# A change to a kernel

A Trainium2 kernel in raw Bass. Each change is traced through the code before it is run; then its result is given, and at the end why.

## The inputs

The reference program's inputs, by name, type and shape:

~~~text
x: float32 [8, 128, 256]
ctx_2048: float32 [8, 128, 256]
mask_BxSxS2_ff0: float32 [8, 128, 128]
mask_BxS2_bk0: bool [8, 128]
g_xattn: float32 [4]
g_ffn: float32 [4]
L0_xattn_ssm_kernel: float32 [16, 256]
L0_xattn_D: float32 [16]
L0_ffn_router_w: float32 [32, 256]
L0_ffn_e_bias: float32 [32]
L0_ffn_W_gate: float32 [32, 256, 128]
L0_ffn_W_up: float32 [32, 256, 128]
L0_ffn_W_down: float32 [32, 128, 256]
L0_ffn_shared_gate: float32 [256, 256]
L0_ffn_shared_up: float32 [256, 256]
L0_ffn_shared_down: float32 [256, 256]
L1_xattn_Wq: float32 [256, 256]
L1_xattn_bq: float32 [256]
L1_xattn_Wkv: float32 [256, 512]
L1_xattn_bkv: float32 [512]
L1_xattn_Wp: float32 [256, 256]
L1_xattn_bp: float32 [256]
L1_ffn_router_w: float32 [16, 256]
L1_ffn_router_bias: float32 [16]
L1_ffn_Wu: float32 [16, 256, 128]
L1_ffn_Wg: float32 [16, 256, 128]
L1_ffn_Wd: float32 [16, 128, 256]
L1_ffn_Su: float32 [1, 256, 256]
L1_ffn_Sg: float32 [1, 256, 256]
L1_ffn_Sd: float32 [1, 256, 256]
L2_xattn_Wq: float32 [256, 256]
L2_xattn_bq: float32 [256]
L2_xattn_Wk: float32 [256, 256]
L2_xattn_bk: float32 [256]
L2_xattn_Wv: float32 [256, 256]
L2_xattn_bv: float32 [256]
L2_ffn_gate_w: float32 [1024, 256]
L2_ffn_gate_b: float32 [1024]
L2_ffn_val_w: float32 [1024, 256]
L2_ffn_val_b: float32 [1024]
L2_ffn_out_w: float32 [256, 1024]
L2_ffn_out_b: float32 [256]
L3_ffn_Wg: float32 [256, 8]
L3_ffn_w1: float32 [8, 256, 1024]
L3_ffn_w2: float32 [8, 1024, 256]
~~~

## The kernel

This version passes the check below. Parts that the changes do not touch are left out, as marked.

~~~python
from contextlib import ExitStack
import concourse.bass as bass
from concourse import mybir
P = 128
NT = 8
T = P * NT
D = 256
DC = D // P
LN_EPS = 1e-5
MAGIC = 12582912.0
F32 = mybir.dt.float32
BF16 = mybir.dt.bfloat16
F16 = mybir.dt.float16
I32 = mybir.dt.int32
U8 = mybir.dt.uint8
ALU = mybir.AluOpType
# ... lines 17 to 22 stand in the diff
    def mark(self, ins):
        self.n += 1
        return ins.then_inc(self.sem, 1)
    def wait(self):
        self.eng.wait_ge(self.sem, self.n)
    def step(self, ins):
        self.mark(ins)
        self.wait()
def build(nc, A, out):
    ctx = ExitStack()
    sems = {}
    def sem(name):
        if name not in sems:
            sems[name] = ctx.enter_context(nc.semaphore(name))
        return sems[name]
    def sb(name, shape, dt=F32):
        return ctx.enter_context(nc.sbuf_tensor(name, shape, dt))
    with ctx:
        psum = ctx.enter_context(nc.psum_tensor("psum", [P, 8 * 512], F32))
        bank = [psum[:, i * 512:(i + 1) * 512] for i in range(8)]
        x = sb("x", [P, NT, D])
        xn = sb("xn", [P, NT, D])
# ... lines 45 to 47 left out
        ident = sb("ident", [P, P])
# ... lines 49 to 51 left out
        onesb = sb("onesb", [P, P], BF16)
        gates = sb("gates", [P, 8])
        tg = sb("tg", [P, 8])
        stats = sb("stats", [P, NT, 6])
        mv = sb("mv", [P, NT, 2])
        std = sb("std", [P, NT])
# ... lines 58 to 65 stand in the diff
            def f32(self, *shape):
                n = 1
                for s in shape:
                    n *= s
                v = self.buf[:, self.at:self.at + n]
                self.at += n
                assert self.at <= self.size, self.at
                return shaped(v, shape)
            def bf16(self, *shape):
                n = 1
                for s in shape:
                    n *= s
                words = (n + 1) // 2
                v = self.buf[:, self.at:self.at + words].bitcast(BF16)
                self.at += words
                assert self.at <= self.size, self.at
                return shaped(v, shape)
            def f16(self, *shape):
                v = self.bf16(*shape)
                return v.bitcast(F16)
# ... lines 86 to 91 left out
        def bcast(ap, axis, n):
            dims = [list(d) for d in ap.ap]
            dims.insert(axis, [0, n])
            return bass.AP(tensor=ap.tensor, offset=ap.offset, ap=dims)
# ... lines 96 to 102 left out
        def tile_stats(seq, tiles):
            merge_stats(seq)
            for t in tiles:
                seq.mark(nc.vector.bn_stats(stats[:, t, :], x[:, t, :]))
            unmerged.extend(tiles)
# ... lines 108 to 180 left out
        def l0x_gpsimd(pool):
# ... lines 182 to 198 left out
            for h in range(H0):
                if h >= KVS:
                    pool.wait_ge(sem("conv_done"), h - KVS + 1)
                for c in range(DC):
                    rows = cTr[:, c, :].rearrange("p (b s) -> p b s", b=NT)[:, :, h * HD0:(h + 1) * HD0]
# ... lines 204 to 234 left out
        def l0x_vector(dve, seq):
            ln_vector(dve, seq, 0)
            dve.wait_ge(sem("xnT_ready"), 4)
            for h in range(H0):
# ... lines 239 to 248 left out
                nc.vector.tensor_reduce(
                    z.rearrange("p c (b s) -> p (c b) s", b=NT)[:, :, h * HD0:(h + 1) * HD0],
                    prod[:, s].rearrange("p c (b j i) -> p (c b) j i", b=NT, j=HD0),
                    AX.X, ALU.add).then_inc(sem("z_ready"), 1)
            dve.wait_ge(sem("tg_ready"), 1)
            for t in range(0, NT, 2):
# ... lines 255 to 258 left out
                seq.mark(nc.vector.scalar_tensor_tensor(x[:, t:t + 2, :].rearrange("p a d -> p (a d)"),
                                                        bank[4 + t // 2][:], tg[:, 0:1],
                                                        x[:, t:t + 2, :].rearrange("p a d -> p (a d)"),
# ... lines 262 to 267 stand in the diff
                self.name, self.E, self.K, self.C, self.gate = name, E, K, C, gate
                self.slots = E * C
                self.y_done = 16 * stores
                self.before = earlier.totals() if earlier else {}
# ... lines 272 to 274 left out
                self.x_dram = nc.dram_tensor(f"{name}_x_dram", [self.slots + K * T, D], F32)
                self.y_dram = nc.dram_tensor(f"{name}_y_dram", [self.slots, D], F32)
# ... lines 277 to 295 left out
                self.idx_from = sb(f"{name}_idx_from", [P, NT, K], I32)
            def sem(self, what):
                return sem(f"moe_{what}")
            def wait(self, eng, what, n):
# ... lines 300 to 306 stand in the diff
                sp.wait_ge(sem("small_consts"), 1)
                sp.dma_start(self.x_dram[0:self.slots, :].rearrange("(g p) d -> p g d", p=P),
                             bcast(zeros[:], 1, self.blocks)).then_inc(self.sem("cleared"), 16)
            def constants(self, pool):
                nc.gpsimd.iota(self.code_base[:], pattern=[[-self.C, self.E]], base=int(self.BIG), channel_multiplier=0,
                               allow_small_or_imprecise_dtypes=True).then_inc(self.sem("consts"), 1)
                nc.gpsimd.iota(self.spare[:], pattern=[[P, NT], [T, self.K]], base=self.slots, channel_multiplier=1,
                               allow_small_or_imprecise_dtypes=True).then_inc(self.sem("consts"), 1)
            def positions_tensor(self, pe, ps):
                E = self.E
                self.wait(pe, "sel_ready", 1)
                pe.wait_ge(sem("small_consts"), 2)
# ... lines 319 to 323 left out
                last.then_inc(self.sem("pos_ready"), 1)
            def slots_vector(self, dve, seq, ps):
                E, K = self.E, self.K
                pos = ps[:, 0:NT * E].rearrange("p (t e) -> p t e", t=NT)
# ... lines 328 to 341 left out
                nc.vector.tensor_tensor(self.idx_to[:], self.idx_f, self.spare[:], ALU.add).then_inc(self.sem("idx_ready"), 1)
                nc.vector.tensor_tensor(self.idx_from[:], self.slot, self.kept, ALU.mult).then_inc(self.sem("idx_ready"), 1)
# ... lines 344 to 354 left out
                            in_=xn[:, t, :], in_offset=None).then_inc(self.sem("scattered"), 16)
            def load_rows_sync(self, sp):
                self.wait(sp, "scattered", 16 * NT * self.K)
                rows = self.x_dram[0:self.slots, :].rearrange("(g p) d -> p g d", p=P)
                for n in range(3):
                    some = slice(self.part * n, min(self.part * (n + 1), self.blocks))
# ... lines 361 to 371 left out
                        last.then_inc(self.sem("rowsT_blocks"), 1)
# ... lines 373 to 380 left out
                        nc.scalar.copy(self.rowsT[:, c, g0 * P:g0 * P + w], bank[2 + n % 2][:, 0:w]).then_inc(self.sem("rowsT_ready"), 1)
# ... lines 382 to 406 left out
                                                       x[:, t, :], ALU.mult, ALU.add).then_inc(self.sem("added"), 1)
# ... lines 408 to 412 left out
        class Dense:
            def __init__(self, name, n, gate, w, loaded, hid, scratch, scale=None, earlier=0, ends=False):
                self.name, self.n, self.gate, self.w, self.loaded = name, n, gate, w, loaded
                self.hid, self.scratch, self.scale, self.earlier = hid, scratch, scale, earlier
                self.ends = ends
            def sem(self, what):
                return sem(f"dense_{what}")
            def wait(self, eng, what, n):
                per_chunk = 4 if what in ("down_done", "x_added") else 2
                eng.wait_ge(self.sem(what), n + per_chunk * self.earlier)
            def up_tensor(self, pe, m):
                w = self.w(m)
                self.loaded(pe, m)
                for half in range(2):
                    u = 2 * m + half
                    if u >= 2:
                        self.wait(pe, "h_ready", u - 1)
                    for j in range(2):
                        for c in range(DC):
                            last = nc.tensor.matmul(bank[2 * half + j][:], w[:, (j * DC + c) * P:(j * DC + c + 1) * P],
                                                    xnT[:, c, half * 512:(half + 1) * 512], start=(c == 0), stop=(c == DC - 1))
                    last.then_inc(self.sem("up_done"), 1)
            def down_tensor(self, pe, m):
                w = self.w(m)
                for half in range(2):
                    self.wait(pe, "h_ready", 2 * m + half + 1)
                    for t2 in range(2):
                        v = 4 * m + 2 * half + t2
                        if v >= 4:
                            self.wait(pe, "x_added", v - 3)
                        for i in range(2):
                            t = half * 4 + t2 * 2 + i
                            last = nc.tensor.matmul(bank[4 + v % 4][:, i * D:(i + 1) * D], self.hid[:, m % 2, t * P:(t + 1) * P],
                                                    w[:, 2 * DC * P:2 * DC * P + D], start=True, stop=True)
                        last.then_inc(self.sem("down_done"), 1)
            def tensor(self, pe):
                for m in range(self.n + 1):
                    if m < self.n:
                        self.up_tensor(pe, m)
                    if m:
                        self.down_tensor(pe, m - 1)
            def scalar(self, act):
                for m in range(self.n):
                    for half in range(2):
                        u = 2 * m + half
                        self.wait(act, "up_done", u + 1)
                        if u >= 2:
                            self.wait(act, "h_ready", u - 1)
                        nc.scalar.activation(self.scratch[:, half, :], bank[2 * half][:], ACT.Silu).then_inc(self.sem("silu_done"), 1)
            def vector(self, dve, seq):
                def up(m):
                    for half in range(2):
                        u = 2 * m + half
                        self.wait(dve, "silu_done", u + 1)
                        if m >= 2:
                            self.wait(dve, "down_done", 4 * (m - 2) + 2 * half + 2)
                        nc.vector.tensor_tensor(self.hid[:, m % 2, half * 512:(half + 1) * 512], self.scratch[:, half, :],
                                                bank[2 * half + 1][:], ALU.mult).then_inc(self.sem("h_ready"), 1)
                def down(m):
                    for v in range(4 * m, 4 * m + 4):
# ... lines 473 to 483 left out
                                                           ALU.mult, ALU.add).then_inc(self.sem("x_added"), 1)
                        else:
                            for i in range(2):
                                ins = nc.vector.scalar_tensor_tensor(x[:, t + i, :], bank[4 + v % 4][:, i * D:(i + 1) * D],
# ... lines 488 to 491 left out
                            ins.then_inc(self.sem("x_added"), 1)
# ... lines 493 to 500 left out
        zeros = sb("zeros", [P, D])
# ... lines 502 to 505 left out
        before = sb("before", [P, P], BF16)
# ... lines 507 to 509 left out
        E0, K0, C0, NG0, TOPG = 32, 4, 40, 8, 3
        GE = E0 // NG0
        r = Region(arena, ARENA)
        moe0 = Moe("moe0", E0, K0, C0, 4, r.f32(E0 * C0 // P, D), r, 4)
# ... lines 514 to 528 left out
        exp_s = r.f32(2, P)
        exp_h = r.f32(2, P)
        exp_hT = r.f32(2, C0)
        y0 = r.f32(E0, D)
        RING0 = 8
# ... lines 534 to 537 left out
        def l0f_sync(sp):
            sp.dma_start(rw0[:], A["l0_router"].rearrange("(c p) e -> p c e", p=P)).then_inc(sem("small_loaded"), 16)
            sp.dma_start(ebias[:], A["l0_ebias"].rearrange("(o n) -> o n", o=1).to_broadcast([P, E0])).then_inc(sem("small_loaded"), 16)
            sp.dma_start(SH0[:], A["l0_shared"].rearrange("m p n -> p m n")).then_inc(sem("small_loaded"), 16)
            moe0.clear_rows(sp)
            for s in range(RING0):
                sp.dma_start(w0[:, s, :], A["l0_experts"][s]).then_inc(sem(f"ring_loaded{s}"), 16)
        def l0f_sync2(sp):
# ... lines 546 to 552 stand in the diff
            nc.gpsimd.memset(zeros[:], 0.0).then_inc(sem("small_consts"), 1)
            nc.gpsimd.affine_select(out=before[:], in_=onesb[:], compare_op=ALU.is_ge, fill=0.0, base=-1,
                                    pattern=[[1, P]], channel_multiplier=-1).then_inc(sem("small_consts"), 1)
            moe0.constants(pool)
            nc.gpsimd.memset(bp2[:], 0.0).then_inc(sem("small_consts"), 1)
            nc.gpsimd.memset(bv4[:], 0.0).then_inc(sem("small_consts"), 1)
            nc.gpsimd.memset(onesf[:], 1.0).then_inc(sem("small_consts"), 1)
            pool.wait_ge(sem("small_consts"), 5)
            nc.gpsimd.affine_select(out=first_row[:], in_=onesf[:], compare_op=ALU.is_ge, fill=0.0, base=0,
                                    pattern=[[0, P]], channel_multiplier=-1).then_inc(sem("small_consts"), 1)
# ... lines 563 to 565 left out
        def l0f_tensor(pe):
# ... lines 567 to 575 left out
            moe0.wait(pe, "idx_ready", 2)
            shared0.tensor(pe)
            l1x_values_tensor(pe)
            moe0.rows_tensor(pe)
            with pe.Fori(0, E0 // RING0) as it:
                def up(s):
                    e = it * RING0 + s
# ... lines 583 to 607 stand in the diff
                    if 1 <= s <= RING0:
# ... lines 609 to 615 stand in the diff
            nc.scalar.activation(scores0.rearrange("p t e -> p (t e)"), bank[4][:, 0:NT * E0], ACT.Sigmoid).then_inc(sem("scores0_ready"), 1)
            shared0.scalar(act)
            l1x_values_scalar(act)
            moe0.rows_scalar(act)
            with act.Fori(0, E0 // RING0) as it:
# ... lines 621 to 635 stand in the diff
            ln_vector(dve, seq, 1)
            dve.wait_ge(sem("scores0_ready"), 1)
            dve.wait_ge(sem("small_loaded"), 16 * 3)
            seq.mark(nc.vector.memset(gval[:, :, NG0:2 * NG0], NONE))
# ... lines 640 to 642 left out
            hi1, lo1, hi2, lo2, top, mid, low, second = gtmp
# ... lines 644 to 658 left out
            nc.vector.tensor_copy(moe0.selb, moe0.sel).then_inc(moe0.sem("sel_ready"), 1)
# ... lines 660 to 668 left out
            moe0.wait(dve, "rowsT_ready", (moe0.blocks + 3) // 4 * DC)
            with dve.Fori(0, E0 // RING0) as it:
                def slots(s):
                    nc.vector.tensor_copy(exp_x[:, s % 4], moe0.rowsT[:, :, bass.ds((it * RING0 + s) * C0, C0)]).then_inc(sem("exp_x_ready"), 1)
                slots(0)
                slots(1)
                for s in range(RING0 + 1):
                    e = it * RING0 + s
# ... lines 677 to 692 stand in the diff
                seq.mark(nc.vector.max(top8[:, t, :], val[:, t, 0:n]))
            seq.wait()
            seq.step(nc.vector.memset(top8[:, :, k:8], NONE))
            for t in range(NT):
# ... lines 697 to 702 stand in the diff
        wq2 = sb("wq2", [P, DC, D])
        wkv2 = sb("wkv2", [P, DC, 2 * D])
# ... lines 705 to 722 left out
        rv.at = RING0 * 768
# ... lines 724 to 735 left out
        r.at = overlay
        SRING2, ESLOTS2, RSLOTS2 = 3, 3, 5
        LAG2, TURN_LAG2, COPY_LAG2 = 6, 4, 3
        HALF_BASE = 1024.0
# ... lines 740 to 746 stand in the diff
        def turned_by_tensor(n):
# ... lines 748 to 754 left out
        def l1x_sync(sp):
            sp.wait_ge(sem("small_consts"), 4)
# ... lines 757 to 765 left out
        def l1x_gpsimd(pool):
            nc.gpsimd.memset(minus_base[:], -HALF_BASE).then_inc(sem("small_consts"), 1)
            nc.gpsimd.memset(identh[:], 0.0).then_inc(sem("small_consts"), 1)
# ... lines 769 to 774 stand in the diff
            nc.gpsimd.memset(qz2_words[ROWS:P, 0], 0.0).then_inc(sem("pads2_ready"), 1)
# ... lines 776 to 797 left out
                sp.wait_ge(sem("values2_done"), n - RSLOTS2 + 1)
# ... lines 799 to 875 left out
                last.then_inc(sem("values2_done"), 1)
            U = H2 * NT
            pe.wait_ge(sem("small_consts"), 9)
# ... lines 879 to 886 left out
            pe.wait_ge(sem("small_consts"), 6)
# ... lines 888 to 895 left out
                    last.then_inc(sem("proj2_done"), 1)
# ... lines 897 to 932 left out
                    act.wait_ge(sem("values2_done"), n - RSLOTS2 + 1)
# ... lines 934 to 954 left out
        def take2(dve, seq, j, dst, first, n, banks=4):
# ... lines 956 to 1020 left out
                dve.wait_ge(sem("values2_done"), GH2 * NT * (g + 1))
# ... lines 1022 to 1038 left out
                dve.wait_ge(sem("proj2_done"), b + 1)
# ... lines 1040 to 1044 left out
        def small_softmax_vector(dve, seq, n, E, ps, shifted, probs, mx, total):
# ... lines 1046 to 1048 left out
            nc.vector.tensor_tensor(shifted, lg, bcast(mx, 2, E), ALU.subtract).then_inc(sem("router_shifted"), 1)
# ... lines 1050 to 1056 left out
        def router_tensor(pe, E, w, ps):
            for t in range(NT):
                for c in range(DC):
# ... lines 1060 to 1069 stand in the diff
        total3 = r.f32(NT)
# ... lines 1071 to 1134 stand in the diff
        r = Region(arena, ARENA)
        r.at = 19 * 1024
# ... lines 1137 to 1159 left out
        class Attention:
            def __init__(self, name, gate, q, k, v, earlier):
                self.name, self.gate, self.q, self.k, self.v, self.earlier = name, gate, q, k, v, earlier
            def sem(self, what):
                return sem(f"attn_{what}")
            def wait(self, eng, what, n):
                per_run = NT if what in ("p_ready", "out_done") else 2
                eng.wait_ge(self.sem(what), n + per_run * self.earlier)
# ... lines 1168 to 1183 left out
            def scalar(self, act):
                for b in range(NT):
                    self.wait(act, "nmax_ready", b // 4 + 1)
                    nc.scalar.activation(p4[:, b, :], s4[:, b, :], ACT.Exp, bias=nmax4[:, b:b + 1],
                                         accum_out=sum4[:, b:b + 1]).then_inc(self.sem("p_ready"), 1)
                for i in range(2):
                    self.wait(act, "p_blocks", i + 1)
                    nc.scalar.copy(pT4[:, 4 * i:4 * i + 4, :].rearrange("p b q -> p (b q)"), bank[6 + i]).then_inc(self.sem("pT_ready"), 1)
            def vector(self, dve, seq, mask, offset=None, valid=None):
# ... lines 1193 to 1205 left out
                for b in range(NT):
# ... lines 1207 to 1210 left out
                    seq.mark(nc.vector.scalar_tensor_tensor(x[:, b, :], bank[b // 2][:, b % 2 * D:(b % 2 + 1) * D], coef4[:, b:b + 1],
                                                            x[:, b, :], ALU.mult, ALU.add))
                seq.wait()
                tile_stats(seq, (NT - 2, NT - 1))
# ... lines 1215 to 1221 stand in the diff
                             (bv4[0:1, :], A["l2_bv"].rearrange("(o n) -> o n", o=1))):
                sp.dma_start(dst, src).then_inc(sem("l2x_loaded"), 16)
        def l2x_sync2(sp):
            shared0.wait(sp, "down_done", 8)
            for j, name in enumerate(("l2_wq", "l2_wk", "l2_wv")):
                sp.dma_start(wx4[:, j], A[name].rearrange("(c p) n -> p c n", p=P)).then_inc(sem("l2x_loaded"), 16)
        L2X_LOADS = 16 * 8
        def l2x_tensor(pe):
# ... lines 1230 to 1239 left out
            for t in range(NT):
                if t % 2 == 0:
                    pe.wait_ge(sem("qk4_ready"), t // 2 + 1)
                ps = bank[t // 2][:, t % 2 * D:(t % 2 + 1) * D]
# ... lines 1244 to 1270 left out
        NW = DC * HID
# ... lines 1272 to 1276 left out
        r.at = 14 * 1024
# ... lines 1278 to 1289 left out
        r.at = 10 * 1024
# ... lines 1291 to 1314 left out
        def split3(seq, part, left, src):
# ... lines 1316 to 1319 left out
            return nc.vector.tensor_copy(part(2), left)
        def bias5_vector(dve, seq):
            dve.wait_ge(sem("l2f_bias_loaded"), 32)
            seq.mark(nc.vector.memset(invT5, 0.0))
# ... lines 1324 to 1331 stand in the diff
        def wabs_scalar(act):
# ... lines 1333 to 1336 left out
                nc.scalar.activation(wjunk5, w5[:, j, :], ACT.Abs, accum_out=wabs5[:, j:j + 1]).then_inc(sem("wabs_done"), 1)
# ... lines 1338 to 1344 stand in the diff
            for j in range(3):
                seq.mark(nc.vector.tensor_scalar(w5[:, j, :], w5[:, j, :], igam5[:, j:j + 1], 1.0, ALU.mult, ALU.min))
# ... lines 1347 to 1350 left out
            for j in range(3):
                nc.vector.tensor_scalar(w5q[:, j, :], w5[:, j, :], MAGIC, None, ALU.subtract).then_inc(sem("w5q_ready"), 1)
        def l2f_tensor(pe):
# ... lines 1354 to 1366 left out
            def up(t):
# ... lines 1368 to 1386 left out
            def down(t):
                pe.wait_ge(sem("hqT5_ready"), t + 1)
                if t == 0:
                    pe.wait_ge(sem("w5q_ready"), 3)
                if t >= 2:
                    pe.wait_ge(sem("y5_ready"), t - 1)
                for c in range(HC):
                    last = nc.tensor.matmul(bank[6 + t % 2][:, 0:D], hqT5[:, t % 2, c * P:(c + 1) * P],
                                            w5q[:, 2, c * D:(c + 1) * D], start=(c == 0), stop=(c == HC - 1))
                last.then_inc(sem("down5_done"), 1)
# ... lines 1397 to 1426 left out
        def gam_vector(dve, seq):
            dve.wait_ge(sem("wsum_done"), 1)
            seq.step(nc.vector.tensor_scalar(gam5[:], bank[0][:, 0:3], 1.0 / (D * HID), 1e-5, ALU.mult, ALU.max))
            nc.vector.reciprocal(igam5[:], gam5[:]).then_inc(sem("gam5_ready"), 1)
# ... lines 1431 to 1504 left out
        E7, K7, C7, FF7 = 8, 2, 320, 1024
        FC7 = FF7 // P
        JT7 = [(0, P), (P, P), (2 * P, C7 - 2 * P)]
        rw7 = sb("rw7", [P, DC, E7])
# ... lines 1509 to 1515 stand in the diff
        total7 = r.f32(NT)
        val7 = r.f32(NT, E7 + 8)
        top7 = r.f32(NT, 8)
        rep7 = r.f32(NT, E7 + 8)
        h7 = r.f32(2, FC7, C7)
        y7 = r.f32(2, 3, D)
        def l3f_sync(sp):
            sp.wait_ge(sem("small_loaded"), 16 * 5)
            sp.dma_start(rw7[:], A["l3_router"].rearrange("(c p) e -> p c e", p=P)).then_inc(sem("small_loaded"), 16)
# ... lines 1525 to 1578 left out
            nc.vector.tensor_copy(moe7.selb, moe7.sel).then_inc(moe7.sem("sel_ready"), 1)
# ... lines 1580 to 1594 left out
        def l3f_gpsimd2(pool):
# ... lines 1596 to 1604 left out
            for i in range(2):
                pool.wait_ge(sem(f"y7_stored{i}"), 32 * (E7 // 2))
# ... lines 1607 to 1609 left out
        def _(sp):
# ... lines 1611 to 1613 left out
            l0f_sync2(sp)
# ... lines 1615 to 1624 stand in the diff
                tiles = slice(half * NT // 2, (half + 1) * NT // 2)
# ... lines 1626 to 1629 left out
        def _(pool):
            l0x_gpsimd(pool)
            l0f_gpsimd(pool)
# ... lines 1633 to 1638 stand in the diff
        @block.scalar
# ... lines 1640 to 1717 left out
~~~

## The check

Each version is built for the chip and then run in the instruction-level simulator with its race detector on. The run must end, and the outputs must be finite and agree with the reference within bounds. A version can fail by a data race, a semaphore race, a deadlock, NaN or inf, wrong values, a read of memory that it has not written, or a refusal by the build. The simulator fills memory that was never written with NaN and refuses most reads of bytes that still belong to an earlier tile.

## Change 1, to the kernel above

~~~diff
--- before.py
+++ after.py
@@ -17,6 +17,7 @@
 ACT = mybir.ActivationFunctionType
 AX = mybir.AxisListType
 ARENA = 25 * 1024
+WRING = 10 * 1024
 class Chain:
     def __init__(self, eng, sem):
         self.eng, self.sem, self.n = eng, sem, 0
@@ -58,8 +59,9 @@
         rstd = sb("rstd", [P, NT])
         newt = sb("newt", [P, NT])
         var_eps = sb("var_eps", [P, NT])
-        arena = sb("arena", [P, ARENA])
-        wring = sb("wring", [P, 10 * 1024])
+        both = sb("both", [P, ARENA + WRING])
+        arena = both[:, 0:ARENA]
+        wring = both[:, ARENA:ARENA + WRING]
         class Region:
             def __init__(self, buf, size):
                 self.buf, self.at, self.size = buf, 0, size
@@ -262,6 +264,8 @@
                                                         ALU.mult, ALU.add))
             seq.wait()
             tile_stats(seq, (NT - 2, NT - 1))
+        def added_up(before, **counts):
+            return {what: before.get(what, 0) + n for what, n in counts.items()}
         class Moe:
             BIG = 8192.0
             def __init__(self, name, E, K, C, gate, rows_buf, r, stores, earlier=None):
@@ -300,7 +304,7 @@
                 eng.wait_ge(self.sem(what), n + self.before.get(what, 0))
             def totals(self):
                 groups = (self.blocks + 3) // 4 * DC
-                return dict(consts=2, sel_ready=1, pos_ready=1, idx_ready=2, cleared=16, scattered=16 * NT * self.K,
+                return added_up(self.before, consts=2, sel_ready=1, pos_ready=1, idx_ready=2, cleared=16, scattered=16 * NT * self.K,
                             rowsT_blocks=groups, rowsT_ready=groups, y_stored=self.y_done, added=NT * self.K,
                             **{f"part{n}_loaded": 16 for n in range(3)}, **{f"gathered{n}": 16 * (NT * self.K // 8) for n in range(8)})
             def clear_rows(self, sp):
@@ -546,7 +550,7 @@
             moe0.load_rows_sync(sp)
             with sp.Fori(1, E0 // RING0) as it:
                 for s in range(RING0):
-                    sp.wait_ge(sem("w0_used"), (it - 1) * RING0 + s + 1)
+                    sp.wait_ge(sem("block_down_done"), (it - 1) * RING0 + s + 1)
                     sp.dma_start(w0[:, s, :], A["l0_experts"][bass.ds(it * RING0 + s, 1)].rearrange("o p n -> p (o n)"))\
                       .then_inc(sem(f"ring_loaded{s}"), 16)
         def l0f_gpsimd(pool):
@@ -583,25 +587,25 @@
                     pe.wait_ge(sem(f"ring_loaded{s}"), (it + 1) * 16)
                     pe.wait_ge(sem("exp_x_ready"), e + 1)
                     if s >= 2:
-                        pe.wait_ge(sem("h0_ready"), e - 1)
+                        pe.wait_ge(sem("block_h_ready"), e - 1)
                     w = w0[:, s, 0:2 * DC * P].rearrange("p (j c n) -> p j c n", j=2, c=DC)
                     for c in range(DC):
                         last = nc.tensor.matmul(bank[s % 2][0:C0, 0:2 * P].rearrange("p (j n) -> p j n", j=2), exp_x[:, s % 4, c, :],
                                                 w[:, :, c, :], start=(c == 0), stop=(c == DC - 1))
-                    last.then_inc(sem("up0_done"), 1)
+                    last.then_inc(sem("block_up_done"), 1)
                 def turn(s):
                     e = it * RING0 + s
-                    pe.wait_ge(sem("h0_ready"), e + 1)
+                    pe.wait_ge(sem("block_h_ready"), e + 1)
                     if s >= 2:
-                        pe.wait_ge(sem("hT0_ready"), e - 1)
-                    nc.tensor.transpose(bank[4 + s % 2][:, 0:P], exp_h[:, s % 2, :], ident[:]).then_inc(sem("h0_turned"), 1)
+                        pe.wait_ge(sem("block_hT_ready"), e - 1)
+                    nc.tensor.transpose(bank[4 + s % 2][:, 0:P], exp_h[:, s % 2, :], ident[:]).then_inc(sem("block_h_turned"), 1)
                 def down(s):
                     e = it * RING0 + s
-                    pe.wait_ge(sem("hT0_ready"), e + 1)
+                    pe.wait_ge(sem("block_hT_ready"), e + 1)
                     if s >= 2:
-                        pe.wait_ge(sem("y0_ready"), e - 1)
+                        pe.wait_ge(sem("block_y_ready"), e - 1)
                     nc.tensor.matmul(bank[2 + s % 2][0:C0, 0:D], exp_hT[:, s % 2, :], w0[:, s, 2 * DC * P:2 * DC * P + D],
-                                     start=True, stop=True).then_inc(sem("w0_used"), 1)
+                                     start=True, stop=True).then_inc(sem("block_down_done"), 1)
                 for s in range(RING0 + 2):
                     if s < RING0:
                         up(s)
@@ -609,7 +613,7 @@
                         turn(s - 1)
                     if s >= 2:
                         down(s - 2)
-                pe.wait_ge(sem("y0_ready"), it * RING0 + RING0)
+                pe.wait_ge(sem("block_y_ready"), it * RING0 + RING0)
         def l0f_scalar(act):
             ln_scalar(act, 1)
             act.wait_ge(sem("router0_done"), 1)
@@ -621,15 +625,15 @@
                 for s in range(RING0 + 2):
                     e = it * RING0 + s
                     if s < RING0:
-                        act.wait_ge(sem("up0_done"), e + 1)
+                        act.wait_ge(sem("block_up_done"), e + 1)
                         if s >= 2:
-                            act.wait_ge(sem("h0_ready"), e - 1)
-                        nc.scalar.activation(exp_s[0:C0, s % 2, :], bank[s % 2][0:C0, 0:P], ACT.Silu).then_inc(sem("silu0_done"), 1)
+                            act.wait_ge(sem("block_h_ready"), e - 1)
+                        nc.scalar.activation(exp_s[0:C0, s % 2, :], bank[s % 2][0:C0, 0:P], ACT.Silu).then_inc(sem("block_silu_done"), 1)
                     if s >= 2:
-                        act.wait_ge(sem("w0_used"), e - 1)
+                        act.wait_ge(sem("block_down_done"), e - 1)
                         nc.scalar.copy(y0[0:C0, bass.ds(e - 2, 1), :].rearrange("p o d -> p (o d)"), bank[2 + s % 2][0:C0, 0:D])\
-                          .then_inc(sem("y0_ready"), 1)
-                act.wait_ge(sem("y0_ready"), it * RING0 + RING0)
+                          .then_inc(sem("block_y_ready"), 1)
+                act.wait_ge(sem("block_y_ready"), it * RING0 + RING0)
                 act.dma_start(moe0.y_dram[bass.ds(it * RING0 * C0, RING0 * C0), :].rearrange("(e c) d -> c e d", c=C0),
                               y0[0:C0, bass.ds(it * RING0, RING0), :]).then_inc(moe0.sem("y_stored"), 16)
         def l0f_vector(dve, seq):
@@ -677,16 +681,16 @@
                     if s + 2 < RING0:
                         slots(s + 2)
                     if s < RING0:
-                        dve.wait_ge(sem("silu0_done"), e + 1)
+                        dve.wait_ge(sem("block_silu_done"), e + 1)
                         if s >= 2:
-                            dve.wait_ge(sem("h0_turned"), e - 1)
+                            dve.wait_ge(sem("block_h_turned"), e - 1)
                         nc.vector.tensor_tensor(exp_h[0:C0, s % 2, :], exp_s[0:C0, s % 2, :], bank[s % 2][0:C0, P:2 * P], ALU.mult)\
-                          .then_inc(sem("h0_ready"), 1)
+                          .then_inc(sem("block_h_ready"), 1)
                     if s:
-                        dve.wait_ge(sem("h0_turned"), e)
+                        dve.wait_ge(sem("block_h_turned"), e)
                         if s >= 3:
-                            dve.wait_ge(sem("w0_used"), e - 2)
-                        nc.vector.tensor_copy(exp_hT[:, (s - 1) % 2, :], bank[4 + (s - 1) % 2][:, 0:C0]).then_inc(sem("hT0_ready"), 1)
+                            dve.wait_ge(sem("block_down_done"), e - 2)
+                        nc.vector.tensor_copy(exp_hT[:, (s - 1) % 2, :], bank[4 + (s - 1) % 2][:, 0:C0]).then_inc(sem("block_hT_ready"), 1)
             combine0_vector(dve, seq)
         def top_mask(seq, val, top8, rep, n, k, mask):
             for t in range(NT):
@@ -697,6 +701,8 @@
                 seq.mark(nc.vector.match_replace(rep[:, t, :], top8[:, t, :], val[:, t, :], TAKEN))
             seq.wait()
             seq.step(nc.vector.tensor_scalar(mask, rep[:, :, 0:n], TAKEN, None, ALU.is_equal))
+        NB3 = 31
+        block_no = sb("block_no", [1, NB3])
         H2, HD2 = 16, 16
         ROWS = 64
         LN255 = 5.541263545158426
@@ -740,7 +746,7 @@
         e2 = r.f32(ESLOTS2, T)
         r2 = [r.f16(T) for _ in range(RSLOTS2)]
         rT2 = [r.f16(T) for _ in range(RSLOTS2)]
-        o2 = r.f32(NT, D)
+        o2 = xn[:]
         oT2 = Region(arena, ARENA).f32(DC, T)
         def bf(i):
             return bank[i].bitcast(BF16)
@@ -769,6 +775,8 @@
             pool.wait_ge(sem("small_consts"), 8)
             nc.gpsimd.affine_select(out=identh[:], in_=identh[:], compare_op=ALU.not_equal, fill=1.0, base=0,
                                     pattern=[[-1, P]], channel_multiplier=1).then_inc(sem("small_consts"), 1)
+            nc.gpsimd.iota(block_no[:], pattern=[[1, NB3]], base=0, channel_multiplier=0,
+                           allow_small_or_imprecise_dtypes=True).then_inc(sem("small_consts"), 1)
             moe0.wait(pool, "added", NT * K0)
             nc.gpsimd.memset(qa2.rearrange("p t h r -> p (t h) r")[:, :, 3 * HD2:ROWS], 0.0).then_inc(sem("pads2_ready"), 1)
             pool.wait_ge(sem("pads2_ready"), 1)
@@ -1060,10 +1068,17 @@
                     last = nc.tensor.matmul(ps[:, t * E:(t + 1) * E], xnT[:, c, t * P:(t + 1) * P], w[:, c, :],
                                             start=(c == 0), stop=(c == DC - 1))
             last.then_inc(sem("router_logits"), 1)
-        E3, N3 = 16, 18
+        E3, K3, WN3 = 16, 2, 768
         rw3 = sb("rw3", [P, DC, E3])
         rbias3 = sb("rbias3", [P, E3])
-        r = Region(arena, ARENA)
+        W3_AT = ARENA + 13 * WN3 - E3 * WN3
+        w3 = both[:, W3_AT:W3_AT + E3 * WN3]
+        r = Region(arena, W3_AT)
+        rows3 = r.f32(NB3, D)
+        at = r.at
+        y3 = r.f32(NB3, D)
+        hid3 = arena[:, at:at + 2 * T].rearrange("p (m n) -> p m n", m=2)
+        scr3 = arena[:, at + 2 * T:at + 2 * T + 1024].rearrange("p (m n) -> p m n", m=2)
         probs3 = r.f32(NT, E3)
         shifted3 = r.f32(NT, E3)
         mx3 = r.f32(NT)
@@ -1071,64 +1086,234 @@
         val3 = r.f32(NT, E3 + 8)
         top3 = r.f32(NT, 8)
         rep3 = r.f32(NT, E3 + 8)
-        mix3 = r.f32(NT, E3)
-        hid3 = r.f32(2, T)
-        scr3 = r.f32(2, 512)
-        W3 = 10 * 1024 // 768
-        w3_at = [(RING0 + s) % W3 for s in range(W3)]
-        def w3(m):
-            a = w3_at[m % W3] * 768
-            return wring[:, a:a + 768]
-        def loaded3(pe, m):
-            slot = w3_at[m % W3]
-            pe.wait_ge(sem(f"ring_loaded{slot}"), 16 * (m // W3 + 1 + (E0 // RING0 if slot < RING0 else 0)))
-        def scale3(m, t):
-            return mix3[:, t, m:m + 1] if m < E3 else tg[:, 5:6]
-        dense3 = Dense("dense3", N3, 5, w3, loaded3, hid3, scr3, scale=scale3, earlier=2, ends=True)
+        sel3 = r.f32(NT, E3)
+        selb3 = r.bf16(NT, E3)
+        weight3 = r.f32(NT, E3)
+        code3 = r.f32(NT, E3)
+        code3_8 = r.f32(NT, 8)
+        kcode3 = r.f32(NT, K3)
+        match3 = r.f32(NT, K3, E3)
+        kweight3 = r.f32(NT, K3)
+        scan3 = r.f32(2, 8 + E3)
+        base3 = r.f32(E3)
+        ended3 = r.f32(NB3, E3)
+        owner3 = r.f32(NB3)
+        sh3 = r.f32(2, WN3)
+        xT3 = r.f32(4, DC, P)
+        s3 = r.f32(2, P)
+        h3 = r.f32(2, P)
+        hT3 = r.f32(2, P)
+        idx3 = sb("idx3", [P, NT, K3], I32)
+        w3_offset = sb("w3_offset", [1, NB3], I32)
+        def shared3_loaded(pe, m):
+            pe.wait_ge(sem("shared3_loaded"), 32)
+        shared3 = Dense("shared3", 2, 5, lambda m: sh3[:, m, :], shared3_loaded, hid3, scr3, earlier=2)
+        class Grouped:
+            PARTS = ((0, 3), (3, 15), (15, NB3))
+            def __init__(self, earlier):
+                self.before = earlier.totals()
+                self.x_dram = nc.dram_tensor("grouped_x_dram", [NB3 * P, D], F32)
+                self.y_dram = nc.dram_tensor("grouped_y_dram", [NB3 * P, D], F32)
+            def sem(self, what):
+                return sem(f"moe_{what}")
+            def wait(self, eng, what, n):
+                eng.wait_ge(self.sem(what), n + self.before.get(what, 0))
+            def totals(self):
+                return added_up(self.before, consts=0, sel_ready=1, pos_ready=1, idx_ready=1, cleared=16 * 16, scattered=16 * NT * K3,
+                                rowsT_blocks=NB3, rowsT_ready=NB3, y_stored=16 * NB3, added=NT * K3,
+                                **{f"part{n}_loaded": 16 for n in range(3)}, **{f"gathered{n}": 16 * (NT * K3 // 8) for n in range(8)})
+        moe3 = Grouped(moe0)
+        def block_wait(eng, what, n):
+            eng.wait_ge(sem(f"block_{what}"), E0 + n)
         def l1f_sync(sp):
             sp.wait_ge(sem("small_loaded"), 16 * 3)
             sp.dma_start(rw3[:], A["l1_router"].rearrange("(c p) e -> p c e", p=P)).then_inc(sem("small_loaded"), 16)
             sp.dma_start(rbias3[:], A["l1_rbias"].rearrange("(o n) -> o n", o=1).to_broadcast([P, E3])).then_inc(sem("small_loaded"), 16)
-        def l1f_weights_sync(sp, m):
-            sp.dma_start(w3(m), A["l1_experts"][m]).then_inc(sem(f"ring_loaded{w3_at[m % W3]}"), 16)
         def l1f_sync2(sp):
             sp.wait_ge(sem("v2_blocks"), 2)
             sp.wait_ge(sem("qkT2_blocks"), H2 // 2)
+            rows = moe3.x_dram.rearrange("(g p) d -> p g d", p=P)
             for n in range(H2 * NT):
                 if not turned_by_tensor(n):
                     l1x_turn_sync(sp, n)
-                if n % 8 == 7 and n // 8 < W3:
-                    l1f_weights_sync(sp, n // 8)
-            for m in range(W3, N3):
-                dense3.wait(sp, "down_done", 4 * (m - W3) + 4)
-                l1f_weights_sync(sp, m)
+                if n % 8 == 3:
+                    some = slice(n // 8 * 2, min(n // 8 * 2 + 2, NB3))
+                    sp.dma_start(rows[:, some, :], bcast(zeros[:], 1, some.stop - some.start)).then_inc(moe3.sem("cleared"), 16)
+                if n % 8 == 7:
+                    sp.dma_start(w3[:, n // 8 * WN3:(n // 8 + 1) * WN3], A["l1_experts"][n // 8]).then_inc(sem("w3_loaded"), 16)
+            sp.wait_ge(sem("values2_done"), H2 * NT)
+            for m in range(2):
+                sp.dma_start(sh3[:, m, :], A["l1_experts"][E3 + m]).then_inc(sem("shared3_loaded"), 16)
+            moe3.wait(sp, "scattered", 16 * NT * K3)
+            for n, (lo, hi) in enumerate(moe3.PARTS):
+                sp.dma_start(rows3[:, lo:hi, :], rows[:, lo:hi, :]).then_inc(moe3.sem(f"part{n}_loaded"), 16)
+            for b in range(NB3):
+                block_wait(sp, "y_ready", b + 1)
+                sp.dma_start(moe3.y_dram[b * P:(b + 1) * P, :], y3[:, b, :]).then_inc(moe3.sem("y_stored"), 16)
         def l1f_tensor(pe):
             ln_tensor(pe, 3)
             pe.wait_ge(sem("xnT_ready"), 16)
             pe.wait_ge(sem("small_loaded"), 16 * 5)
             router_tensor(pe, E3, rw3, bank[6])
-            dense3.tensor(pe)
+            shared3.up_tensor(pe, 0)
+            ps = bank[5]
+            moe3.wait(pe, "sel_ready", 1)
+            nc.tensor.matmul(ps[:, 0:NT * E3], before[:], selb3.rearrange("p t e -> p (t e)"),
+                             start=True, stop=False, skip_group_check=True)
+            for j in range(NT):
+                last = nc.tensor.matmul(ps[:, (j + 1) * E3:(NT + 1) * E3], onesb[:], bcast(selb3[:, j, :], 1, NT - j),
+                                        start=False, stop=(j == NT - 1), skip_group_check=True)
+            last.then_inc(moe3.sem("pos_ready"), 1)
+            shared3.up_tensor(pe, 1)
+            moe3.wait(pe, "idx_ready", 1)
+            shared3.down_tensor(pe, 0)
+            shared3.down_tensor(pe, 1)
+            pe.wait_ge(sem("map3_ready"), 1)
+            starts = [pe.value_load(w3_offset[0:1, b:b + 1], min_val=0, max_val=(E3 - 1) * WN3) for b in range(NB3)]
+            pe.wait_ge(sem("w3_loaded"), 16 * E3)
+            def turn_rows(b):
+                for n, (lo, hi) in enumerate(moe3.PARTS):
+                    if b == lo:
+                        moe3.wait(pe, f"part{n}_loaded", 16)
+                if b >= 2:
+                    moe3.wait(pe, "rowsT_ready", b - 1)
+                for c in range(DC):
+                    last = nc.tensor.transpose(bank[2 + b % 2][:, c * P:(c + 1) * P], rows3[:, b, c * P:(c + 1) * P], ident[:])
+                last.then_inc(moe3.sem("rowsT_blocks"), 1)
+            def up(b):
+                moe3.wait(pe, "rowsT_ready", b + 1)
+                if b >= 2:
+                    block_wait(pe, "h_ready", b - 1)
+                w = w3[:, bass.ds(starts[b], WN3)][:, 0:2 * D].rearrange("p (j c n) -> p j c n", j=2, c=DC)
+                for c in range(DC):
+                    last = nc.tensor.matmul(bank[b % 2][:, 0:2 * P].rearrange("p (j n) -> p j n", j=2), xT3[:, b % 4, c, :],
+                                            w[:, :, c, :], start=(c == 0), stop=(c == DC - 1))
+                last.then_inc(sem("block_up_done"), 1)
+            def turn_h(b):
+                block_wait(pe, "h_ready", b + 1)
+                if b >= 2:
+                    block_wait(pe, "hT_ready", b - 1)
+                nc.tensor.transpose(bank[4 + b % 2][:, 0:P], h3[:, b % 2, :], ident[:]).then_inc(sem("block_h_turned"), 1)
+            def down(b):
+                block_wait(pe, "hT_ready", b + 1)
+                if b >= 2:
+                    block_wait(pe, "y_ready", b - 1)
+                w = w3[:, bass.ds(starts[b], WN3)][:, 2 * D:3 * D]
+                nc.tensor.matmul(bank[6 + b % 2][:, 0:D], hT3[:, b % 2, :], w, start=True, stop=True).then_inc(sem("block_down_done"), 1)
+            shared3.wait(pe, "x_added", 8)
+            turn_rows(0)
+            turn_rows(1)
+            for b in range(NB3 + 2):
+                if b < NB3:
+                    up(b)
+                if b + 2 < NB3:
+                    turn_rows(b + 2)
+                if 1 <= b <= NB3:
+                    turn_h(b - 1)
+                if b >= 2:
+                    down(b - 2)
             wsum_tensor(pe)
         def l1f_scalar(act):
             ln_scalar(act, 3)
             small_softmax_scalar(act, 1, shifted3, probs3)
-            dense3.scalar(act)
+            shared3.scalar(act)
+            def copy_rows(b):
+                moe3.wait(act, "rowsT_blocks", b + 1)
+                if b >= 4:
+                    block_wait(act, "up_done", b - 3)
+                nc.scalar.copy(xT3[:, b % 4].rearrange("p c t -> p (c t)"), bank[2 + b % 2][:, 0:DC * P]).then_inc(moe3.sem("rowsT_ready"), 1)
+            copy_rows(0)
+            copy_rows(1)
+            for b in range(NB3):
+                block_wait(act, "up_done", b + 1)
+                if b >= 2:
+                    block_wait(act, "h_ready", b - 1)
+                nc.scalar.activation(s3[:, b % 2, :], bank[b % 2][:, 0:P], ACT.Silu).then_inc(sem("block_silu_done"), 1)
+                if b + 2 < NB3:
+                    copy_rows(b + 2)
+            moe3.wait(act, "y_stored", 16 * NB3)
             wabs_scalar(act)
         def l1f_vector(dve, seq):
             ln_vector(dve, seq, 3)
             dve.wait_ge(sem("small_loaded"), 16 * 5)
             small_softmax_vector(dve, seq, 1, E3, bank[6], shifted3, probs3, mx3, total3)
             seq.mark(nc.vector.memset(val3[:, :, E3:E3 + 8], NONE))
+            seq.mark(nc.vector.memset(scan3[:, :, 0:8], 0.0))
             seq.step(nc.vector.tensor_tensor(val3[:, :, 0:E3], bank[6][:, 0:NT * E3].rearrange("p (t e) -> p t e", t=NT),
                                              bcast(rbias3[:], 1, NT), ALU.add))
-            top_mask(seq, val3, top3, rep3, E3, 2, mix3)
-            seq.step(nc.vector.tensor_tensor(mix3, mix3, probs3, ALU.mult))
-            seq.step(nc.vector.tensor_reduce(total3, mix3, AX.X, ALU.add))
+            top_mask(seq, val3, top3, rep3, E3, K3, sel3)
+            nc.vector.tensor_copy(selb3, sel3).then_inc(moe3.sem("sel_ready"), 1)
+            seq.step(nc.vector.tensor_tensor(weight3, sel3, probs3, ALU.mult))
+            seq.step(nc.vector.tensor_reduce(total3, weight3, AX.X, ALU.add))
             seq.step(nc.vector.reciprocal(total3, total3))
-            seq.step(nc.vector.scalar_tensor_tensor(mix3, mix3, tg[:, 5:6], bcast(total3, 2, E3), ALU.mult, ALU.mult))
+            seq.step(nc.vector.scalar_tensor_tensor(weight3, weight3, tg[:, 5:6], bcast(total3, 2, E3), ALU.mult, ALU.mult))
+            moe3.wait(dve, "pos_ready", 1)
+            pos = bank[5][:, 0:NT * E3].rearrange("p (t e) -> p t e", t=NT)
+            count = bank[5][:, NT * E3:(NT + 1) * E3]
+            first, second = scan3[:, 0, :], scan3[:, 1, :]
+            seq.step(nc.vector.tensor_scalar(first[:, 8:], count, 63.5, 1.0 / P, ALU.add, ALU.mult))
+            seq.step(nc.vector.tensor_scalar(first[:, 8:], first[:, 8:], MAGIC, MAGIC, ALU.add, ALU.subtract))
+            for shift in (1, 2, 4, 8):
+                seq.step(nc.vector.tensor_tensor(second[:, 8:], first[:, 8:], first[:, 8 - shift:8 + E3 - shift], ALU.add))
+                first, second = second, first
+            seq.step(nc.vector.tensor_scalar(base3, first[:, 7:7 + E3], -float(P), Moe.BIG, ALU.mult, ALU.add))
+            seq.step(nc.vector.scalar_tensor_tensor(code3, pos, -1.0, bcast(base3, 1, NT), ALU.mult, ALU.add))
+            seq.step(nc.vector.tensor_tensor(code3, code3, sel3, ALU.mult))
+            for t in range(NT):
+                seq.mark(nc.vector.max(code3_8[:, t, :], code3[:, t, :]))
+            seq.wait()
+            seq.step(nc.vector.tensor_copy(kcode3, code3_8[:, :, 0:K3]))
+            nc.vector.tensor_scalar(idx3[:], kcode3, -1.0, Moe.BIG, ALU.mult, ALU.add).then_inc(moe3.sem("idx_ready"), 1)
+            dve.wait_ge(sem("small_consts"), 10)
+            seq.step(nc.vector.tensor_tensor(ended3[0:1], bcast(first[0:1, 8:], 1, NB3), bcast(block_no[:], 2, E3), ALU.is_le))
+            seq.step(nc.vector.tensor_reduce(owner3[0:1], ended3[0:1], AX.X, ALU.add))
+            nc.vector.tensor_scalar(w3_offset[:], owner3[0:1], E3 - 1.0, float(WN3), ALU.min, ALU.mult).then_inc(sem("map3_ready"), 1)
+            seq.step(nc.vector.tensor_tensor(match3, bcast(code3, 2, K3), bcast(kcode3, 3, E3), ALU.is_equal))
+            seq.step(nc.vector.tensor_tensor(match3, match3, bcast(weight3, 2, K3), ALU.mult))
+            seq.step(nc.vector.tensor_reduce(kweight3, match3, AX.X, ALU.add))
+            shared3.vector(dve, seq)
+            for b in range(NB3 + 2):
+                if b < NB3:
+                    block_wait(dve, "silu_done", b + 1)
+                    if b >= 2:
+                        block_wait(dve, "h_turned", b - 1)
+                    nc.vector.tensor_tensor(h3[:, b % 2, :], s3[:, b % 2, :], bank[b % 2][:, P:2 * P], ALU.mult).then_inc(sem("block_h_ready"), 1)
+                if 1 <= b <= NB3:
+                    m = b - 1
+                    block_wait(dve, "h_turned", m + 1)
+                    if m >= 2:
+                        block_wait(dve, "down_done", m - 1)
+                    nc.vector.tensor_copy(hT3[:, m % 2, :], bank[4 + m % 2][:, 0:P]).then_inc(sem("block_hT_ready"), 1)
+                if b >= 2:
+                    m = b - 2
+                    block_wait(dve, "down_done", m + 1)
+                    nc.vector.tensor_copy(y3[:, m, :], bank[6 + m % 2][:, 0:D]).then_inc(sem("block_y_ready"), 1)
+            for n in range(NT * K3):
+                t, k = n // K3, n % K3
+                moe3.wait(dve, f"gathered{n % 8}", 16 * (n // 8 + 1))
+                if k:
+                    moe3.wait(dve, "added", n)
+                nc.vector.scalar_tensor_tensor(x[:, t, :], rows3[:, n, :], kweight3[:, t, k:k + 1], x[:, t, :],
+                                               ALU.mult, ALU.add).then_inc(moe3.sem("added"), 1)
+                if k:
+                    moe3.wait(dve, "added", n + 1)
+                    tile_stats(seq, (t,))
+            gam_vector(dve, seq)
             bias5_vector(dve, seq)
-            dense3.vector(dve, seq)
-            gam_vector(dve, seq)
+        def l1f_gpsimd(pool):
+            moe3.wait(pool, "idx_ready", 1)
+            moe3.wait(pool, "cleared", 16 * 16)
+            for t in range(NT):
+                for k in range(K3):
+                    nc.gpsimd.indirect_dma_start(
+                        out=moe3.x_dram[:, :], out_offset=bass.IndirectOffsetOnAxis(ap=idx3[:, t, k:k + 1], axis=0),
+                        in_=xn[:, t, :], in_offset=None).then_inc(moe3.sem("scattered"), 16)
+            moe3.wait(pool, "y_stored", 16 * NB3)
+            for n in range(NT * K3):
+                t, k = n // K3, n % K3
+                nc.gpsimd.indirect_dma_start(
+                    out=rows3[:, n, :], out_offset=None, in_=moe3.y_dram[:, :],
+                    in_offset=bass.IndirectOffsetOnAxis(ap=idx3[:, t, k:k + 1], axis=0)).then_inc(moe3.sem(f"gathered{n % 8}"), 16)
         wx4 = SH0[:].rearrange("p m n -> p (m n)").rearrange("p (j c n) -> p j c n", j=3, c=DC)
         bqk4 = sb("bqk4", [P, 2, DC])
         HID = 4 * D
@@ -1215,7 +1400,7 @@
         attn4 = Attention("attn4", 2, qT4, kT4, v4, 0)
         attn6 = Attention("attn6", 3, xnT[:], cT[:], ctok[:], 1)
         def l2x_sync(sp):
-            sp.wait_ge(sem("proj2_done"), 4)
+            block_wait(sp, "y_ready", NB3)
             for dst, src in ((mask4, A["mask4"].rearrange("b q k -> q b k")),
                              (mask6u, A["mask6"].rearrange("(o b) k -> o (b k)", o=1).to_broadcast([P, NT * P])),
                              (bqk4[:, 0, :], A["l2_bq"]), (bqk4[:, 1, :], A["l2_bk"]),
@@ -1324,8 +1509,7 @@
             nc.vector.memset(biasT5, 0.0).then_inc(sem("bias5_split"), 1)
             split3(seq, lambda i: bias5_parts[:, i], bias5_left[:], bias5[:]).then_inc(sem("bias5_split"), 1)
         def l2f_sync2(sp):
-            assert w3_at[(N3 - 1) % W3] * 768 >= 3 * NW and all(w3_at[m % W3] * 768 >= 3 * NW for m in range(W3, N3))
-            dense3.wait(sp, "down_done", 4 * W3)
+            block_wait(sp, "y_ready", NB3)
             for j, name in enumerate(("l2_gate_w", "l2_val_w", "l2_out_w")):
                 sp.dma_start(w5[:, j, :].rearrange("p (c n) -> p c n", n=HID if j < 2 else D),
                              A[name].rearrange("(c p) n -> p c n", p=P)).then_inc(sem(f"w5_loaded{j}"), 16)
@@ -1338,7 +1522,7 @@
         def wsum_tensor(pe):
             pe.wait_ge(sem("wabs_done"), 3)
             pe.wait_ge(sem("small_consts"), 6)
-            dense3.wait(pe, "h_ready", 2 * N3)
+            block_wait(pe, "h_ready", NB3)
             nc.tensor.matmul(bank[0][:, 0:3], onesf[:], wabs5[:], start=True, stop=True).then_inc(sem("wsum_done"), 1)
         def ternary_vector(dve, seq):
             dve.wait_ge(sem("gam5_ready"), 1)
@@ -1509,7 +1693,7 @@
         WN7 = DC * FF7 + FC7 * D
         w7 = wring[:, 0:2 * WN7].rearrange("p (s n) -> p s n", s=2)
         r = Region(arena, ARENA)
-        moe7 = Moe("moe7", E7, K7, C7, 7, r.f32(E7 * C7 // P, D), r, 0, earlier=moe0)
+        moe7 = Moe("moe7", E7, K7, C7, 7, r.f32(E7 * C7 // P, D), r, 0, earlier=moe3)
         probs7 = r.f32(NT, E7)
         shifted7 = r.f32(NT, E7)
         mx7 = r.f32(NT)
@@ -1615,10 +1799,10 @@
             l2f_bias_sync(sp)
             l1f_sync(sp)
             l1f_sync2(sp)
+            l2f_sync2(sp)
             l2x_sync(sp)
             l2x_sync2(sp)
             l2f_sync(sp)
-            l2f_sync2(sp)
             l3f_sync(sp)
             l3f_sync2(sp)
             for half in range(2):
@@ -1633,6 +1817,7 @@
             l0f_gpsimd2(pool)
             l1x_gpsimd(pool)
             l1x_rounds_gpsimd(pool)
+            l1f_gpsimd(pool)
             l3x_gpsimd(pool)
             l3f_gpsimd(pool)
             l3f_gpsimd2(pool)
~~~

### Trace

1. Hunks in order.
   - `WRING`; `both` replaces `arena` and `wring` with one [P, 35840] tensor and two views.
   - `added_up`; `totals` becomes cumulative.
   - The layer-0 expert semaphores become `block_*`.
   - `NB3 = 31` and `block_no` are added. `o2` moves onto `xn`. A Pool iota adds a tenth `small_consts`.
   - Dense layer 3 becomes `shared3` (2 chunks) plus `Grouped` (31 blocks of 128 rows, dynamic weight offsets, scatter, gather).
   - `l2x_sync`, `l2f_sync2` and `wsum_tensor` wait on `block_*`; `l2f_sync2` moves ahead of `l2x_sync`.
   - `moe7` counts from `moe3`; Pool gains `l1f_gpsimd`.

2. Space. `W3_AT` = 25600 + 9984 - 12288 = 23296, and `w3` ends at 35584 of 35840. In the region, `rows3` takes 0..7936 and `y3` 7936..15872. The small tiles bring it to 17983, `sh3` to 19519, `xT3` to 20543, and `s3`, `h3`, `hT3` to 21311, below 23296. `hid3` and `scr3` lie at 7936..11008 inside `y3`. The regions fit.

3. Do the early `w3` loads hit live attention data? `m` 0..2 land at arena 23296..25600 while layer 1 attention runs. Moving `o2` to `xn` frees 2048 words, but the `overlay` offset is left out, so the overlap cannot be settled. Slots from wring 0 upward are loaded after `sp.wait_ge(sem("qkT2_blocks"), H2 // 2)`, whose PE work follows layer 0's experts by engine order.

4. Does 31 blocks suffice? There are 2048 assignments over 16 experts: at most 16 full blocks plus 15 partial ones, so 31. The rounding: count 0 gives 63.5/128, to 0; 1 gives 64.5/128, to 1; 128 gives 191.5/128, to 1; 129 gives 192.5/128, to 2. The scan with shifts 1, 2, 4, 8 reads zeroed pads in `scan3`, and four swaps return to the first buffer. `first[:, 7:7+E3]` is the exclusive prefix. The code is 8192 minus the slot, positive and exact. `ended <= b` summed gives the owner; `min` with 15 keeps the offset at or below 11520.

5. Positions in bank 5: the first matmul writes columns 0..128 with `start=True`. The j=0 matmul writes 16..144 with `start=False`. Columns 128..144 have clear bits, so they are overwritten, then summed, as the Trainium skill's PSUM page describes. `shared3.up_tensor` uses banks 0 to 3 meanwhile, and `down_tensor` uses banks 4 to 7 only after `idx_ready`, which follows the DVE reads of bank 5. This closes.

6. The block pipeline. `up(b)` uses bank b%2 after `h_ready` b-1. `turn_rows(b)` uses bank 2+b%2 after `rowsT_ready` b-1. `turn_h` uses banks 4 and 5 after `hT_ready`, and `down` uses 6 and 7 after `y_ready`. `copy_rows(b)` reuses `xT3` slot b%4 after `up_done` b-3, that is, after `up(b-4)`.
   - Trip 0: PE waits `rowsT_ready` 1, from `copy_rows(0)`, then `up(0)`, then `turn_rows(2)` waits `rowsT_ready` 1.
   - Trip 15: ACT `copy_rows(17)` follows PE `turn_rows(17)`; DVE's hT 14 follows `turn_h(14)`, which needs h 14.
   - Last, b = 32: `down(30)` needs hT 30, made in DVE trip 31.
   No cycle appears. The base of 32 equals layer 0's 32 increments of each `block_*` semaphore.

7. Who holds `x` and `xn`? `shared3`'s x writes come before PE's `shared3.wait(pe, "x_added", 8)`, and the DVE adds follow through `silu_done`. Scatters read `xn` after `idx_ready`, which follows router logits made from `xnT`, itself turned from `xn`. The take into `o2` lies in left-out lines.

8. `small_consts`: 6 after layer 0, then minus_base, identh and its select give 9, and the iota 10. DVE waits for 10 before reading `block_no`. PE's wait for 9 precedes only the later iota of the same Pool queue. This closes.

9. DMA semaphore counts. `cleared`: n%8 == 3 gives 16 DMAs, the last covering block 30 alone; only the full 256 is waited on. `w3_loaded` is waited on in full (256), `shared3_loaded` in full (32), `scattered` in full (256), and `y_stored` in full (496). Each `part{n}` has one DMA. A wait for the full total has no ambiguity.

10. Is `gathered{n % 8}` also safe? Pool runs `for n in range(NT * K3)` with no wait inside the loop, and each gather ends `.then_inc(moe3.sem(f"gathered{n % 8}"), 16)`. Gather 0 and gather 8 both increment `gathered0`; 1 and 9 share `gathered1`; 7 and 15 share `gathered7`. DVE at n = 0 waits `gathered0` at 64 + 16 = 80, as `moe0` left 16 * 4 = 64. At n = 8 it waits for 96.

11. Can gather 8 be in flight while the wait for 80 is pending? Its issue needs only the earlier `y_stored` wait. No `added` wait holds it, because each gather has its own `rows3` slot. The Trainium skill's DMA page says a DMA's 16 engines each post +1 independently, and that two DMAs in flight sharing one semaphore let a 16·(k+1) wait pass before DMA k has landed. With 15 engines done with gather 0 and one of those done with gather 8, the count is 80 while a share of `rows3[:, 0, :]` is missing. One Pool queue does not cure this: per-engine order does not order the 16 engines together.

12. Could a later line close it? `moe3.wait(dve, "added", n)` orders DVE with itself, and Pool never waits on it. The file's other shared semaphores are guarded: `l1f_sync` waits `small_loaded` at 48 before adding loads, and `ring_loaded{s}` is reissued only after `block_down_done`. The gather guard in `Moe` is left out and is not needed for this finding. The fault stands.

13. Remaining places. `wsum_tensor` writes bank 0 after `h_ready` 31, whose last bank-0 reader is block 30. `l2f_sync2` loads after `y_ready` 31, when all `w3` reads are over. `moe7.before` gets every key from `Grouped.totals`. Whether `wjunk5` touches `kweight3` at 17376 is in left-out lines. The 31 `value_load` results may press PE registers; the Trainium skill does not say how many there are.

14. Weighing. Routing arithmetic, banks and pipeline hold on the printed lines. The hidden overlaps remain possible only. The plain fault is the wait on `gathered0` that increments of gathers 0 and 8 can meet together, with nothing ordering the second DMA after the wait. The forecast is a semaphore race reported at the layer-1 combine; the remaining doubt is whether the detector treats one Pool queue's gathers as ordered.

Verdict before the run: it fails with a semaphore race (chance of passing: 27 in 100).

### Result

The version failed with a semaphore race.

~~~text
SemaphoreRace: DVE (I-10263) waits for semaphore $155 moe_gathered0 >= 80, which can be met by Pool (I-1505) (incremented it to 80) and also by Pool (I-1529) (incremented it to 96): on hardware the wait may pass after either.
~~~

## Trying a fix

Steps 10 and 11 found this: DVE's wait for `moe_gathered0` at 80 is the one at n = 0, and the Pool increments to 80 and 96 are gathers 0 and 8. The repair can order each second-lap gather after DVE's wait on the first; `added` already records that.

~~~diff
--- before.py
+++ after.py
@@ -1312,4 +1312,6 @@
             for n in range(NT * K3):
                 t, k = n // K3, n % K3
+                if n >= 8:
+                    moe3.wait(pool, "added", n - 7)
                 nc.gpsimd.indirect_dma_start(
                     out=rows3[:, n, :], out_offset=None, in_=moe3.y_dram[:, :],
~~~

Before gather n, Pool waits for `added` at 32 + n - 7, which DVE reaches only after its `gathered` wait for n - 8. Gather 8 therefore cannot help to meet 80, and all eight pairs are covered. DVE needs gathers 0 to 7 first, and these are not held, so no cycle forms. No space or semaphore total changes. The remaining risk is an overlap in left-out lines, such as `wjunk5` against live layer-1 tiles. Chance of passing: 77 in 100.

The patched version passed the check.

The run confirms that the race on `moe_gathered0` is gone and that no second fault stops this check; the patched version was not run on a chip. The patch cures the fault: the wait also holds gathers 9 to 15, which pair with 1 to 7 on the other semaphores. It orders gather n after add n - 8, a little more than the wait at n - 8 that the rule accepts. The printed lines show no other place to mend.

## Why change 1 failed

The deciding rule is in the Trainium skill's DMA page: a DMA's engines post their increments independently, so a second DMA in flight on the same semaphore can fill the first one's count. For a wait for at least a count of DMA increments, an increment that the wait did not count is safe only if it is ordered after the wait or after the increments that the wait counted. Gather 8's increment was ordered after neither, and the race detector reports that.

The starting kernel's layer 1 was dense and had no such gathers; the guard in `Moe` is left out.

On a chip the add could read `rows3[:, 0, :]` before every share has landed (not run).

The trace in hindsight. Steps 10 and 11 decided it. Step 12 is false in "Pool never waits on it": the layer-1 code has `moe0.wait(pool, "added", NT * K0)`, a Pool wait on `moe_added` at 32. It precedes these gathers and asks for no `moe3` add, so the finding holds. Step 4 is false in "at most 16 full blocks plus 15 partial ones": with 16 full blocks none is partial, and 16 partial blocks can occur beside 15 full ones, for example when each expert's count is a multiple of 128 plus 8. The bound of 31 blocks still holds.

The message settles the doubt in step 14: the increments of gathers 0 and 8, on one Pool queue, are not taken as ordered. The patched version's pass settles, for this check, step 3's `w3` overlap, step 7's `o2` on `xn`, and step 13's `wjunk5` and `value_load` registers, since it keeps all of them.

To carry over. When a change adds a loop of DMAs that rotates over a few completion semaphores, check each wait that does not ask for the total of all DMAs on its semaphore. The next DMA on that semaphore must be ordered after the consumer's wait, or after the increments that this wait counts. Separate destination slots and a shared Pool queue do not provide that order.
